# A change to a kernel

A Trainium2 kernel in Tile for eight cores. Each change is traced through the code before it is run; then its result is given, and at the end why.

## The inputs

From the reference program:

~~~python
kernel_name = 'mk_adaln_d1_jaxref_r8_90efab'
~~~

The reference program's inputs, by name, type and shape, before any split over the cores:

~~~text
L0_attn_x: bfloat16 [4, 1024, 128]
L0_attn_conv_w: bfloat16 [128, 1, 4]
L0_attn_conv_b: bfloat16 [128]
L0_attn_x_proj_dt_w: bfloat16 [64, 128]
L0_attn_dt_proj_w: bfloat16 [128, 64]
L0_attn_dt_proj_b: bfloat16 [128]
L0_attn_B_proj_w: bfloat16 [16, 128]
L0_attn_C_proj_w: bfloat16 [16, 128]
L0_attn_A_log: bfloat16 [128, 16]
L0_attn_D_param: bfloat16 [128]
L0_ffn_gate_w: bfloat16 [8, 128]
L0_ffn_gate_b: bfloat16 [8]
L0_ffn_w1: bfloat16 [8, 128, 176]
L0_ffn_b1: bfloat16 [8, 176]
L0_ffn_w3: bfloat16 [8, 128, 176]
L0_ffn_b3: bfloat16 [8, 176]
L0_ffn_w2: bfloat16 [8, 176, 128]
L0_ffn_b2: bfloat16 [8, 128]
L0_ffn_sw1: bfloat16 [128, 176]
L0_ffn_sb1: bfloat16 [176]
L0_ffn_sw3: bfloat16 [128, 176]
L0_ffn_sb3: bfloat16 [176]
L0_ffn_sw2: bfloat16 [176, 128]
L0_ffn_sb2: bfloat16 [128]
L0_c: bfloat16 [4, 128]
L0_wmod: bfloat16 [128, 768]
~~~

## The kernel

This version passes the check below.

~~~python
import ml_dtypes
import numpy as np
import concourse.bass as bass
import concourse.tile as tile
from concourse import mybir
from concourse.libnrt import (
    PhysicalAddress,
    get_dma_mask_from_physical,
    logical_to_physical_core_id,
)
F32 = mybir.dt.float32
F32R = mybir.dt.float32r
I32 = mybir.dt.int32
BF16 = mybir.dt.bfloat16
ACT = mybir.ActivationFunctionType
ALU = mybir.AluOpType
AX = mybir.AxisListType
POOL = mybir.EngineType.Pool
P = 128
NT = 4
T = 512
G = 16
E = 8
HP = 192
BP = {3, 5, 7, 9, 11, 13, 15}
CP = {0, 1, 2, 4, 5, 6, 8, 9, 10, 12, 13, 14}
GD = {7, 10}
MP = {3, 4, 5, 7, 8, 9}
QR = 16
def input_shard_spec():
    return {
        "L0_attn_x": (("core_a", "core_b"), None, None),
        "L0_c": (("core_a", "core_b"), None),
    }
def _constants():
    ident = np.eye(P)
    sel = np.broadcast_to(np.array([0.0, 1.0]), (P, 2))
    spread = np.zeros((P, P))
    for e in range(E):
        spread[e, e * QR : (e + 1) * QR] = 1.0
    return np.concatenate([ident, sel, spread], axis=1).astype(ml_dtypes.bfloat16)
def _route(arm, rank):
    src = int(arm) % 128
    lg = arm.logical - arm.logical % 8 + rank
    dst = logical_to_physical_core_id(lg, arm.node_id_4, trn_type="TRN2")
    pa = PhysicalAddress.from_phys(dst, node_id=arm.node_id_4)
    return pa, get_dma_mask_from_physical(src, dst)
def kernel(tc, ins, outs):
    nc = tc.nc
    I = {k.replace("L0_attn_", "a_").replace("L0_ffn_", "f_").replace("L0_", ""): v[tuple(slice(None) for _ in v.shape)] for k, v in ins.items()}
    out = outs[0]
    const_d = nc.inline_tensor(_constants(), name="const_tab")
    with (
        tc.sbuf_pool(name="const", bufs=1) as cp,
        tc.sbuf_pool(name="work", bufs=1) as wp,
        tc.sbuf_pool(name="scan", bufs=8) as sp,
        tc.psum_pool(name="psum", bufs=6) as pp,
        tc.psum_pool(name="psum_y", bufs=1) as py,
    ):
        E_ = mybir.EngineType
        half = nc.vector.snap(nc.vector.partition_id() % 2)
        carry = [cp.tile([P, 1], BF16, name=f"carry{q}") for q in range(G)]
        gather = [cp.tile([P, 8, 256], BF16, name=f"gather{k}") for k in range(2)]
        warm = cp.tile([P, T], BF16, name="warm")
        xh = cp.tile([P, P], BF16, name="xh")
        early = cp.tile([P, 1], BF16, name="early")
        with tc.manual_schedule(engines={E_.PE, E_.Activation, E_.DVE, E_.Pool}):
            nc.vector.memset(warm[:], 0.0)
            nc.vector.tensor_copy(early[:], warm[:, bass.ds(half, 1)])
            nc.vector.memset(xh[:], 1.0)
        for cq in carry:
            nc.vector.memset(cq[:], 0.0)
        for g in gather:
            nc.gpsimd.memset(g[:], 0.0)
        with tc.collective(
            replica_groups=[list(range(8))],
            shared_outs=[*(cq[:] for cq in carry), *(g[:] for g in gather)],
            sems=G + 4,
        ) as cc:
            for arm in tc.SwitchCoreId([POOL]):
                me = arm.logical % 8
                cc.wait_entry_barrier(synchronizes=[*(g[:] for g in gather), *(cq[:] for cq in carry)])
                if me % 2:
                    n = bin(_route(arm, me - 1)[1]).count("1")
                    for q in range(G):
                        cc.wait_inc(cc.sems[q], n, acquire=[carry[q][:]])
            with tc.manual_schedule(engines={E_.PE, E_.Activation, E_.DVE, E_.Pool}):
                _body(tc, nc, I, const_d, cp, wp, sp, pp, py, carry, gather, warm, xh, half, out, cc)
def _body(tc, nc, I, const_d, cp, wp, sp, pp, py, carry, gather, warm, xh, half, out, cc):
    V, S, GP, PE, SY = nc.vector, nc.scalar, nc.gpsimd, nc.tensor, nc.sync
    def ps(shape, dt=F32):
        return pp.tile(shape, dt, name="ps", tag="ps")
    def ct(shape, dt, name):
        return cp.tile(shape, dt, name=name)
    x = I["a_x"]
    const = ct([P, 258], BF16, "const")
    x_sb = ct([P, 2 * T], BF16, "x_sb")
    colb = ct([P, 4], BF16, "colb")
    rows = ct([40, P], BF16, "rows")
    wmod = ct([P, 6 * P], BF16, "wmod")
    convw = ct([P, 4], BF16, "convw")
    wx = ct([64, P], BF16, "wx")
    wdt = ct([P, 64], BF16, "wdt")
    alog = ct([P, 16], BF16, "alog")
    eps = ct([P, 1], F32, "eps")
    V.memset(eps[:], 1e-5)
    def warm_up(k, d=None):
        d = ps([P, T]) if d is None else d
        for _ in range(k):
            PE.matmul(d[:], warm[:, 0:P], warm[:], start=True, stop=True)
    d0 = ps([P, T])
    warm_up(9, d0)
    S.preload_act_table_set("natural_log_exp_and_others")
    S.dma_start(out=colb[:, 0:1], in_=I["c"][0, :].unsqueeze(1))
    S.dma_start(out=xh[0:3, :], in_=x[0, 509:512, :])
    S.dma_start(out=const[:], in_=const_d[:, :])
    SY.dma_start(
        out=x_sb[:].rearrange("p (s f) -> p s f", s=2),
        in_=x[0, :, :].rearrange("(s p j) d -> p s (j d)", s=2, j=NT),
    )
    SY.dma_start(out=wmod[:], in_=I["wmod"][:, :])
    SY.dma_start(out=alog[:], in_=I["a_A_log"][:, :])
    SY.dma_start(out=convw[:], in_=I["a_conv_w"][:, 0, :])
    SY.dma_start(out=colb[:, 1:2], in_=I["a_conv_b"].unsqueeze(1))
    SY.dma_start(out=wx[:], in_=I["a_x_proj_dt_w"][:, :])
    SY.dma_start(out=wdt[:], in_=I["a_dt_proj_w"][:, :])
    SY.dma_start(out=rows[0:16, :], in_=I["a_B_proj_w"][:, :])
    SY.dma_start(out=rows[16:32, :], in_=I["a_C_proj_w"][:, :])
    SY.dma_start(out=rows[32:40, :], in_=I["f_gate_w"][:, :])
    SY.dma_start(out=colb[:, 2:3], in_=I["a_dt_proj_b"].unsqueeze(1))
    SY.dma_start(out=colb[:, 3:4], in_=I["a_D_param"].unsqueeze(1))
    gateb = ct([P, E], BF16, "gateb")
    w1m = ct([P, E + 1, P], BF16, "w1m")
    w3m = ct([P, E + 1, P], BF16, "w3m")
    w1r = ct([P, 448], BF16, "w1r")
    w3r = ct([P, 448], BF16, "w3r")
    w2m = ct([P, E + 1, P], BF16, "w2m")
    w2r = ct([P, 4, P], BF16, "w2r")
    brow = ct([1, 2, 9 * 176 + 16], BF16, "brow")
    b2 = ct([E + 1, P], BF16, "b2")
    for i, n in ((0, "1"), (1, "3")):
        wm, wr = (w1m, w1r) if i == 0 else (w3m, w3r)
        wv = I["f_w" + n].rearrange("e d h -> d e h")
        SY.dma_start(out=wm[:, 0:E, :], in_=wv[:, :, 0:P])
        for q in range(3):
            SY.dma_start(
                out=wr[:, q * P : (q + 1) * P].rearrange("p (e r) -> p e r", e=E),
                in_=wv[:, :, P + QR * q : P + QR * (q + 1)],
            )
    for i, n in ((0, "1"), (1, "3")):
        SY.dma_start(out=brow[:, i, 0 : 8 * 176], in_=I["f_b" + n].rearrange("e h -> (e h)").unsqueeze(0))
        SY.dma_start(out=brow[:, i, 8 * 176 : 9 * 176], in_=I["f_sb" + n].unsqueeze(0))
    for i, n in ((0, "1"), (1, "3")):
        wm, wr = (w1m, w1r) if i == 0 else (w3m, w3r)
        SY.dma_start(out=wm[:, E, :], in_=I["f_sw" + n][:, 0:P])
        SY.dma_start(out=wr[:, 384:432], in_=I["f_sw" + n][:, P:176])
    for e in range(E):
        SY.dma_start(out=w2m[:, e, :], in_=I["f_w2"][e, 0:P, :])
    SY.dma_start(out=w2m[:, E, :], in_=I["f_sw2"][0:P, :])
    GP.memset(w2r[:, 3, :], 0.0)
    for lo in (0, 64):
        SY.dma_start(out=w2r[lo : lo + 48, 3, :], in_=I["f_sw2"][P:176, :])
    for q in range(3):
        SY.dma_start(out=w2r[:, q, :], in_=I["f_w2"][:, P + QR * q : P + QR * (q + 1), :])
    SY.dma_start(out=b2[0:E, :], in_=I["f_b2"][:, :])
    SY.dma_start(out=b2[E : E + 1, :], in_=I["f_sb2"].unsqueeze(0))
    SY.dma_start(out=gateb[:], in_=I["f_gate_b"].unsqueeze(0).to_broadcast([P, E]))
    ident = const[:, 0:128]
    sel = const[:, 128:130]
    sc = wp.tile([P, 2], F32, name="sc")
    s3 = wp.tile([P, 3], BF16, name="s3")
    st = wp.tile([P, 5, 6], F32, name="st")
    mv = wp.tile([P, 5, 2], F32, name="mv")
    ec = wp.tile([P, 1], F32, name="ec")
    S.activation(ec[:], colb[:, 0:1], ACT.Exp, scale=-1.0)
    nA = ct([P, G], F32, "nA")
    S.activation(nA[:], alog[:], ACT.Exp)
    split = [
        lambda: V.tensor_scalar(ec[:], ec[:], 1.0, None, ALU.add),
        lambda: V.reciprocal(ec[:], ec[:]),
        lambda: V.tensor_tensor(sc[:, 0:1], colb[:, 0:1], ec[:], ALU.mult),
        lambda: V.tensor_copy(s3[:, 0:1], sc[:, 0:1]),
        lambda: V.tensor_tensor(sc[:, 1:2], sc[:, 0:1], s3[:, 0:1], ALU.subtract),
        lambda: V.tensor_copy(s3[:, 1:2], sc[:, 1:2]),
        lambda: V.tensor_tensor(s3[:, 2:3], sc[:, 1:2], s3[:, 1:2], ALU.subtract),
    ]
    for j in range(4):
        V.bn_stats(st[:, j, :], x_sb[:, bass.ds(half * T + j * P, P)])
        if j:
            split[j - 1]()
    for j in range(4):
        V.bn_aggr(mv[:, j, :], st[:, j, :])
        split[j + 3]()
    def rstd_of(mv, n, name):
        v = wp.tile([P, n], F32, name=name + "v")
        S.activation(v[:], mv[:, :, 1], ACT.Ln, bias=eps[:])
        r = wp.tile([P, n], F32, name=name)
        S.activation(r[:], v[:], ACT.Exp, scale=-0.5)
        return r
    r1 = rstd_of(mv[:, 0:4, :], 4, "r1")
    V.bn_stats(st[:, 4, :], xh[:])
    V.bn_aggr(mv[:, 4, :], st[:, 4, :])
    r1h = rstd_of(mv[:, 4:5, :], 1, "r1h")
    x_my = ct([P, T], BF16, "x_my")
    V.tensor_copy(x_my[:], x_sb[:, bass.ds(half * T, T)])
    ident = const[:, 0:128]
    sel = const[:, 128:130]
    identr = ct([P, P], F32R, "identr")
    V.tensor_copy(identr[:], ident)
    identf = ct([P, P], F32, "identf")
    GP.tensor_copy(identf[:], ident)
    convf = wp.tile([P, 4], F32, name="convf")
    GP.tensor_copy(convf[:], convw[:])
    mask = ct([P, 1], F32, "mask")
    V.tensor_copy(mask[:], sel[:, bass.ds(half, 1)])
    mod_ps = ps([P, 5, 3])
    for i in range(5):
        PE.matmul(mod_ps[:, i, :], wmod[:, i * P : (i + 1) * P], s3[:], start=True, stop=True)
    gb_ps = ps([P, P])
    for i in range(3):
        PE.matmul(gb_ps[:], s3[:, i : i + 1].to_broadcast([P, P]), wmod[:, 5 * P :], start=(i == 0), stop=(i == 2))
    acc = [py.tile([P, 2, P], F32, name=f"acc{k}") for k in range(2)]
    def accm(j):
        return acc[j // 2][:, j % 2, :]
    for k in range(2):
        PE.matmul(
            acc[k][:],
            ident,
            x_my[:, 2 * k * P : (2 * k + 2) * P],
            start=True,
            stop=False,
            skip_group_check=True,
        )
    diagc = [ct([P, P], F32R, f"diagc{k}") for k in range(4)]
    for k in (3, 2, 1, 0):
        GP.tensor_scalar(diagc[k][:], identf[:], convf[:, k : k + 1], None, ALU.mult)
    mod = ct([P, 5], F32, "mod")
    sca1 = ct([P, 2], F32, "sca1")
    halo = ct([P, 2], F32, "halo")
    nm1 = wp.tile([P, 2], F32, name="nm1")
    V.scalar_tensor_tensor(nm1[:, 0:1], mv[:, 2:3, 0], -1.0, r1[:, 2:3], ALU.mult, ALU.mult)
    z = [wp.tile([P, P], F32R, name=f"z{j}") for j in range(5)]
    zf = [ps([P, T]) for _ in range(2)]
    zT = [t[:, 0 : 2 * P].rearrange("p (j d) -> p j d", j=2) for t in zf]
    zhT = ps([P, 4])
    warm_up(4, zf[0])
    hT = ct([P, T + 4], F32R, "hT")
    hv = hT[:, 4 : T + 4].rearrange("p (c j) -> p j c", j=NT)
    def norm1(j):
        V.tensor_scalar(
            z[j][:], x_my[:, j * P : (j + 1) * P], mv[:, j, 0:1], r1[:, j : j + 1], ALU.subtract, ALU.mult
        )
    norm1(0)
    S.activation(z[2][:], x_my[:, 2 * P : 3 * P], ACT.Identity, bias=nm1[:, 0:1], scale=r1[:, 2:3])
    V.scalar_tensor_tensor(nm1[:, 1:2], mv[:, 4:5, 0], -1.0, r1h[:], ALU.mult, ALU.mult)
    norm1(1)
    V.tensor_reduce(mod[:], mod_ps[:], AX.X, ALU.add)
    norm1(3)
    S.activation(z[4][:], xh[:], ACT.Identity, bias=nm1[:, 1:2], scale=r1h[:])
    for j in (0, 2, 1, 3):
        PE.matmul(zT[j // 2][:, j % 2, :], z[j][:], identr[:], start=True, stop=True)
    wr_ps = [ps([64, T]), ps([P, T])]
    wrv = [t[:].bitcast(BF16) for t in wr_ps]
    V.tensor_scalar(sca1[:, 0:1], mod[:, 1:2], 1.0, None, ALU.add)
    V.tensor_scalar(sca1[:, 1:2], mod[:, 4:5], 1.0, None, ALU.add)
    warm_up(2, wr_ps[1])
    PE.matmul(zhT[:], z[4][0:4, :], identr[0:4, 0:4], start=True, stop=True)
    PE.transpose(wrv[0][:, 0:P], wdt[:], ident)
    V.tensor_scalar(halo[:, 0:1], sca1[:, 0:1], mask[:], None, ALU.mult)
    V.tensor_scalar(halo[:, 1:2], mod[:, 0:1], mask[:], None, ALU.mult)
    V.tensor_scalar(hv[:, 0:2, :], zT[0], sca1[:, 0:1], mod[:, 0:1], ALU.mult, ALU.add)
    S.activation(hv[:, 2:4, :], zT[1], ACT.Identity, bias=mod[:, 0:1], scale=sca1[:, 0:1])
    S.preload_act_table_set("silu_and_others")
    V.tensor_scalar(hT[:, 1:4], zhT[:, 0:3], halo[:, 0:1], halo[:, 1:2], ALU.mult, ALU.add)
    wdtT = wp.tile([64, P], BF16, name="wdtT")
    V.tensor_copy(wdtT[:], wrv[0][:, 0:P])
    cols = ct([P, 4], F32, "cols")
    conv_b, dt_b, d_col = (cols[:, i : i + 1] for i in (1, 2, 3))
    V.tensor_copy(cols[:, 0:2], colb[:, 0:2])
    cv = ps([P, T])
    for k in (3, 2, 1, 0):
        PE.matmul(cv[:], diagc[k][:], hT[:, 1 + k : 1 + k + T], start=(k == 3), stop=(k == 0))
    m_ps = ps([P, T])
    PE.matmul(m_ps[:, 0:P], wx[:], wdtT[:], start=True, stop=True)
    PE.transpose(wrv[1][:, 0:40], rows[:], ident[0:40, 0:40])
    mg = ct([P, P], F32R, "mg")
    V.tensor_copy(mg[:], m_ps[:, 0:P])
    bcT = ct([P, 32], F32R, "bcT")
    V.tensor_copy(bcT[:], wrv[1][:, 0:32])
    xc = ct([P, T], F32R, "xc")
    S.activation(xc[:], cv[:], ACT.Silu, bias=conv_b)
    S.preload_act_table_set("softplus")
    gateT = ct([P, E], BF16, "gateT")
    V.tensor_copy(gateT[:], wrv[1][:, 32:40])
    V.tensor_copy(cols[:, 2:4], colb[:, 2:4])
    def clamp(dst, src, shape, name):
        sg = wp.tile(shape, F32, name=name + "_s")
        GP.tensor_scalar(sg[:], src, 0.0, 2.0, ALU.is_ge, ALU.mult)
        GP.tensor_scalar(sg[:], sg[:], -1.0, None, ALU.add)
        ab = wp.tile(shape, F32, name=name + "_a")
        GP.tensor_tensor(ab[:], src, sg[:], ALU.mult)
        GP.tensor_scalar(ab[:], ab[:], 0.25, None, ALU.max)
        GP.tensor_tensor(dst, ab[:], sg[:], ALU.mult)
    ga = ct([P, 1], F32, "ga")
    clamp(ga[:], mod[:, 2:3], [P, 1], "ga")
    diagd = ct([P, P], F32R, "diagd")
    dga = ct([P, 1], F32, "dga")
    GP.tensor_tensor(dga[:], ga[:], d_col, ALU.mult)
    GP.tensor_scalar(diagd[:], identf[:], dga[:], None, ALU.mult)
    gbr = wp.tile([P, P], F32, name="gbr")
    V.tensor_copy(gbr[:], gb_ps[:])
    gb = ct([P, P], BF16, "gb")
    clamp(gb[:], gbr[:], [P, P], "gb")
    b1c = ct([P, 2, 13], F32, "b1c")
    GP.memset(brow[:, :, 9 * 176 :], 0.0)
    GP.memset(w1r[:, 432:448], 0.0)
    GP.memset(w3r[:, 432:448], 0.0)
    rrow = ct([1, 2, 3, P], BF16, "rrow")
    for i in range(2):
        GP.tensor_copy(
            rrow[:, i, :, :].rearrange("p q (e r) -> p q e r", e=E),
            brow[:, i, 0 : 8 * 176].rearrange("p (e h) -> p e h", e=E)[:, :, P:176].rearrange(
                "p e (q r) -> p q e r", q=3
            ),
        )
    V.tensor_scalar(nA[:], nA[:], -1.0, None, ALU.mult)
    def brow_of(i, k):
        if k < 9:
            return brow[:, i, k * 176 : k * 176 + P]
        return rrow[:, i, k - 9, :] if k < 12 else brow[:, i, 8 * 176 + P :]
    rp = ps([P, T])
    warm_up(3, rp)
    PE.matmul(rp[:], mg[:], xc[:], start=True, stop=True)
    bc_ps = ps([P, NT, 32])
    for j in range(NT):
        PE.matmul(bc_ps[:, j, :], xc[:, j * P : (j + 1) * P], bcT[:], start=True, stop=True)
    dt = ct([P, T], BF16, "dt")
    S.activation(dt[:], rp[:], ACT.Softplus, bias=dt_b)
    S.preload_act_table_set("natural_log_exp_and_others")
    bc = ct([P, NT, 32], BF16, "bc")
    V.tensor_copy(bc[:], bc_ps[:])
    xg = ct([P, T], BF16, "xg")
    V.tensor_scalar(xg[:], xc[:], ga[:], None, ALU.mult)
    u = ct([P, T], BF16, "u")
    V.tensor_tensor(u[:], xg[:], dt[:], ALU.mult)
    bcast, av, bv, cv_ = {}, {}, {}, {}
    hs = {}
    def spread(n, halves=(0, 1), dummies=0):
        if n not in bcast:
            t32 = ps([P, T])
            warm_up(dummies, t32)
            bcast[n] = t32[:].bitcast(BF16).rearrange("p (i f) -> p i f", i=2)
        t = bcast[n]
        for i in halves:
            for j in range(NT):
                PE.transpose(
                    t[:, i, j * P : (j + 1) * P], bc[:, j, 16 * i + n : 16 * i + n + 1].to_broadcast([P, P]), ident
                )
        cv_[n] = t[:, 1, :]
    def decay(n):
        av[n] = sp.tile([P, T], BF16, name="a")
        S.activation(av[n][:], dt[:], ACT.Exp, scale=nA[:, n : n + 1])
    tbs = {}
    def keep_b(n):
        tbs[n] = sp.tile([P, T], BF16, name="tb")
        S.copy(tbs[n][:], bcast[n][:, 0, :])
    def drive(n):
        bv[n] = sp.tile([P, T], BF16, name="b")
        if n in BP:
            GP.tensor_tensor(bv[n][:], u[:], tbs[n][:], ALU.mult)
        else:
            V.tensor_tensor(bv[n][:], u[:], bcast[n][:, 0, :], ALU.mult)
    def keep_c(n):
        if n in CP:
            t = sp.tile([P, T], BF16, name="tcc")
            S.copy(t[:], bcast[n][:, 1, :])
            cv_[n] = t[:]
    def scan(n):
        hs[n] = sp.tile([P, T], BF16, name="h")
        V.tensor_tensor_scan(hs[n][:], av[n][:], bv[n][:], carry[n][:], ALU.mult, ALU.add)
    def send(n):
        for arm in tc.SwitchCoreId([POOL]):
            me = arm.logical % 8
            if me % 2 == 0:
                pa, m = _route(arm, me + 1)
                cc.remote_dma(
                    carry[n][:],
                    hs[n][:, T - 1 : T],
                    remote_sem=cc.sems[n],
                    pid=pa.pnc,
                    routing_id=pa.rid,
                    dma_engine_mask=m,
                )
    hcs = {}
    def combine(n):
        hcs[n] = sp.tile([P, T], BF16, name="hc")
        eng = GP if n in CP else V
        eng.tensor_tensor(hcs[n][:], hs[n][:], cv_[n], ALU.mult)
    def gather_y(n):
        for j in range(NT):
            PE.matmul(accm(j), hcs[n][:, j::NT], ident, start=False, stop=False, skip_group_check=True)
    def bias_columns():
        b1_ps = ps([P, T])
        bp = b1_ps[:, 0:26].rearrange("p (i k) -> p i k", i=2)
        for i in range(2):
            for k in range(13):
                for lo, hi in ((0, 64), (64, P)) if k == 12 else ((0, P),):
                    PE.matmul(bp[lo:hi, i, k : k + 1], brow_of(i, k), ident[0:1, 0:1], start=True, stop=True)
        return bp
    LA = 4
    for n in range(LA):
        spread(n)
    for j in range(NT):
        PE.matmul(accm(j), xc[:, j::NT], diagd[:], start=False, stop=False, skip_group_check=True)
    drive(0)
    decay(0)
    decay(1)
    keep_b(3)
    drive(1)
    drive(2)
    keep_c(0)
    scan(0)
    drive(3)
    for n in range(G):
        if n + 2 < G:
            decay(n + 2)
        if n:
            scan(n)
        if n + 3 < G and n + 3 not in BP:
            drive(n + 3)
        if n + LA < G:
            spread(n + LA, dummies=1)
        else:
            if n == 12:
                dw = ps([P, T])
                b1p = bias_columns()
            warm_up({12: 2, 13: 2, 14: 3, 15: 3}[n], dw)
        if n + 1 < G:
            keep_c(n + 1)
        if n + LA < G and n + LA in BP:
            keep_b(n + LA)
        if n >= 1 and n - 1 not in CP:
            combine(n - 1)
        send(n)
        if n and n + 3 < G and n + 3 in BP:
            drive(n + 3)
        if n in CP:
            combine(n)
        if n >= 3:
            gather_y(n - 3)
    gather_y(G - 3)
    warm_up(4, dw)
    gather_y(G - 2)
    combine(G - 1)
    gather_y(G - 1)
    gv_ = gb[:].unsqueeze(1)
    GP.tensor_tensor(w2m[:, 8:9, :], w2m[:, 8:9, :], gv_, ALU.mult)
    GP.tensor_tensor(w2r[:], w2r[:], gv_.to_broadcast([P, 4, P]), ALU.mult)
    GP.tensor_tensor(b2[:], b2[:], gb[0 : E + 1, :], ALU.mult)
    GP.tensor_tensor(w2m[:, 0:8, :], w2m[:, 0:8, :], gv_.to_broadcast([P, 8, P]), ALU.mult)
    warm_up(6, dw)
    st2 = wp.tile([P, NT, 6], F32, name="st2")
    mv2 = wp.tile([P, NT, 2], F32, name="mv2")
    rw = ct([P, NT, E + 2], BF16, "rw")
    r2 = []
    for k in range(2):
        for j in (2 * k, 2 * k + 1):
            V.bn_stats(st2[:, j, :], accm(j))
        for j in (2 * k, 2 * k + 1):
            V.bn_aggr(mv2[:, j, :], st2[:, j, :])
        r2.append(rstd_of(mv2[:, 2 * k : 2 * k + 2, :], 2, f"r2{k}"))
    GP.memset(rw[:], 1.0)
    V.tensor_copy(b1c[:], b1p)
    z2 = [wp.tile([P, P], BF16, name=f"z2{j}") for j in range(NT)]
    z2f = [ps([P, T]) for _ in range(2)]
    z2T = [t[:, 0:P].bitcast(BF16) for t in z2f]
    for j in range(NT):
        V.tensor_scalar(
            z2[j][:], accm(j), mv2[:, j, 0:1], r2[j // 2][:, j % 2 : j % 2 + 1], ALU.subtract, ALU.mult
        )
        PE.transpose(z2T[j // 2][:, (j % 2) * P : (j % 2 + 1) * P], z2[j][:], ident)
    h2 = ct([P, T], BF16, "h2")
    S.preload_act_table_set("silu_and_others")
    V.tensor_scalar(h2[:, 0:256], z2T[0], sca1[:, 1:2], mod[:, 3:4], ALU.mult, ALU.add)
    V.tensor_scalar(h2[:, 256:512], z2T[1], sca1[:, 1:2], mod[:, 3:4], ALU.mult, ALU.add)
    units = [8, 12, 9, 10, 11, 0, 1, 2, 3, 4, 5, 6, 7]
    NU = len(units)
    U = {}
    def cols_of(i):
        return T // 2 if units[i] == 12 else T
    def up(i):
        k = units[i]
        g3 = ps([P, T])
        g1 = ps([P, T])
        for g, wm, wr in ((g3, w3m, w3r), (g1, w1m, w1r)):
            if k < 9:
                PE.matmul(g[:], wm[:, k, :], h2[:], start=True, stop=True)
            elif k < 12:
                PE.matmul(g[:], wr[:, (k - 9) * P : (k - 8) * P], h2[:], start=True, stop=True)
            else:
                for q in range(2):
                    PE.matmul(
                        g[64 * q : 64 * q + 64, 0:256],
                        wr[:, 384:448],
                        h2[:, 256 * q : 256 * q + 256],
                        start=True,
                        stop=True,
                    )
        U[i] = [g1, g3]
    def evac(i):
        n = cols_of(i)
        t = sp.tile([P, T], BF16, name="g3s")
        c3 = b1c[:, 1, units[i] : units[i] + 1]
        if i in GD:
            V.tensor_scalar(t[:, 0:n], U[i][1][:, 0:n], c3, None, ALU.add)
        else:
            S.activation(t[:, 0:n], U[i][1][:, 0:n], ACT.Identity, bias=c3)
        U[i].append(t)
    def prod(i):
        k, n = units[i], cols_of(i)
        t = sp.tile([P, T], BF16, name="pr")
        V.scalar_tensor_tensor(t[:, 0:n], U[i][0][:, 0:n], b1c[:, 0, k : k + 1], U[i][2][:, 0:n], ALU.add, ALU.mult)
        U[i].append(t)
    def silu(i, part=None):
        n = cols_of(i)
        if not part:
            U[i].append(sp.tile([P, T], BF16, name="s"))
        w = slice(0, n) if part is None else slice(256 * part, 256 * part + 256)
        S.activation(U[i][4][:, w], U[i][3][:, w], ACT.Silu)
    rbm = {}
    def weigh(i, part=None):
        if i < 2:
            return
        k = units[i]
        if not part:
            U[i].append(sp.tile([P, T], BF16, name="s2"))
        w = slice(0, T) if part is None else slice(256 * part, 256 * part + 256)
        rb = rbm[k]
        (GP if i in MP else V).tensor_tensor(U[i][5][:, w], U[i][4][:, w], rb[:, w], ALU.mult)
    def down(i, part=None):
        k, t = units[i], U[i][-1]
        for j in range(NT) if part is None else (2 * part, 2 * part + 1):
            if k < 12:
                l, r = t[:, j * P : (j + 1) * P], w2m[:, k, :] if k < 9 else w2r[:, k - 9, :]
            else:
                lo = 64 * (j // 2)
                l, r = t[lo : lo + 64, (j % 2) * P : (j % 2 + 1) * P], w2r[lo : lo + 64, 3, :]
            PE.matmul(accm(j), l, r, start=False, stop=(i == NU - 1), skip_group_check=True)
    lg = ps([P, T])
    lgv = lg[:, 0 : NT * E].rearrange("p (j e) -> p j e", j=NT)
    g3a = ps([P, T])
    warm_up(1, lg)
    for q in range(2):
        PE.matmul(g3a[:, 256 * q : 256 * q + 256], w3m[:, E, :], h2[:, 256 * q : 256 * q + 256], start=True, stop=True)
        for j in (2 * q, 2 * q + 1):
            PE.matmul(lgv[:, j, :], h2[:, j * P : (j + 1) * P], gateT[:], start=True, stop=True)
    g1a = ps([P, T])
    PE.matmul(g1a[:], w1m[:, E, :], h2[:], start=True, stop=True)
    U[0] = [g1a, g3a]
    for i in range(1, 3):
        up(i)
    mx = wp.tile([P, NT], F32, name="mx")
    V.tensor_reduce(mx[:], lgv, AX.X, ALU.max)
    ex = wp.tile([P, NT, E], F32, name="ex")
    V.tensor_tensor(ex[:], lgv, mx[:].unsqueeze(2).to_broadcast([P, NT, E]), ALU.subtract)
    th = wp.tile([P, NT, E], F32, name="th")
    evac(0)
    S.activation(th[:], ex[:], ACT.Tanh, scale=0.5)
    for i in range(1, 3):
        evac(i)
    prod(0)
    silu(0)
    up(3)
    evac(3)
    dn = wp.tile([P, NT, E], F32, name="dn")
    V.tensor_scalar(dn[:], th[:], -1.0, 1.0, ALU.mult, ALU.add)
    V.tensor_scalar(th[:], th[:], 1.0, None, ALU.add)
    V.reciprocal(dn[:], dn[:])
    prod(1)
    silu(1)
    up(4)
    evac(4)
    V.tensor_tensor(ex[:], th[:], dn[:], ALU.mult)
    sm = wp.tile([P, NT], F32, name="sm")
    V.tensor_reduce(sm[:], ex[:], AX.X, ALU.add)
    prod(2)
    silu(2)
    up(5)
    evac(5)
    V.reciprocal(sm[:], sm[:])
    V.tensor_tensor(ex[:], ex[:], sm[:].unsqueeze(2).to_broadcast([P, NT, E]), ALU.mult)
    bi = wp.tile([P, NT, E], F32, name="bi")
    V.tensor_tensor(bi[:], ex[:], gateb[:].unsqueeze(1).to_broadcast([P, NT, E]), ALU.add)
    top = wp.tile([P, NT, 8], F32, name="top")
    for j in range(NT):
        V.max(top[:, j, :], bi[:, j, :])
    V.tensor_tensor(bi[:], bi[:], top[:, :, 1:2].to_broadcast([P, NT, E]), ALU.is_ge)
    V.tensor_tensor(rw[:, :, 0:E], ex[:], bi[:], ALU.mult)
    prod(3)
    rwT_ps = ps([P, T])
    rwTv = rwT_ps[:, 0 : T // 2].bitcast(BF16)
    warm_up(4, rwT_ps)
    for j in range(NT):
        PE.transpose(rwTv[0 : E + 1, j * P : (j + 1) * P], rw[:, j, 0 : E + 1], ident)
    rwT = wp.tile([E + 1, T], BF16, name="rwT")
    S.copy(rwT[:], rwTv[0 : E + 1, :])
    silu(3)
    rbr = ct([P, T], BF16, "rbr")
    rbr_ps = ps([P, T])
    warm_up(2, rbr_ps)
    PE.matmul(rbr_ps[:], const[0:E, 130:258], rwT[0:E, :], start=True, stop=True)
    S.copy(rbr[:], rbr_ps[:])
    for k in range(3):
        rbm[9 + k] = rbr
    for k in range(E):
        rbm[k] = ct([P, T], BF16, f"rb{k}")
        SY.dma_start(out=rbm[k][:], in_=rwT[k : k + 1, :].unsqueeze(1).to_broadcast([1, P, T]))
    weigh(3)
    prod(4)
    lag = {0: 6, 1: 6, 2: 7, 3: 7, 4: 8, 5: 9, 6: 10, 7: 11, 8: 12, 9: 14, 10: 12, 11: 13}
    for i in range(4, NU + 1):
        if i + 2 < NU:
            up(i + 2)
            evac(i + 2)
        if i < NU - 1:
            silu(i)
        if i + 1 < NU:
            prod(i + 1)
        if i == 4:
            weigh(2)
        if i in MP:
            weigh(i)
        if i > 4 and i - 1 not in MP and i < NU:
            weigh(i - 1)
        if i == NU - 1:
            for k in range(2):
                silu(i, k)
        for q in range(NU - 1):
            if lag[q] == i:
                down(q)
        if i == 7:
            for j in range(NT):
                PE.matmul(
                    accm(j), rwT[:, j * P : (j + 1) * P], b2[:], start=False, stop=False, skip_group_check=True
                )
    for k in range(2):
        weigh(NU - 1, k)
        down(9, k)
        down(NU - 1, k)
    o = [cp.tile([P, 256], BF16, name=f"o{k}") for k in range(2)]
    nc.vector.tensor_copy(o[0][:], acc[0][:].rearrange("p j d -> p (j d)"))
    nc.scalar.copy(o[1][:], acc[1][:].rearrange("p j d -> p (j d)"))
    gv = [g[:].rearrange("p (b s) f -> p b s f", s=2) for g in gather]
    for arm in tc.SwitchCoreId([POOL]):
        me = arm.logical % 8
        if me:
            pa, m = _route(arm, 0)
            for k in range(2):
                cc.remote_dma(
                    gather[k][:, me, :],
                    o[k][:],
                    remote_sem=cc.sems[G + 2 * k + me % 2],
                    pid=pa.pnc,
                    routing_id=pa.rid,
                    dma_engine_mask=m,
                )
        else:
            for k in range(2):
                for par in range(2):
                    rs = range(2 - par, 8, 2)
                    n = sum(bin(_route(arm, r)[1]).count("1") for r in rs)
                    cc.wait_inc(cc.sems[G + 2 * k + par], n, acquire=[gather[k][:, r, :] for r in rs])
    ov = out[:, :, :].rearrange("b (s p j) d -> p b s (j d)", s=2, j=NT)
    for k, q in ((0, nc.sync), (1, nc.scalar)):
        ok = ov[:, :, :, 256 * k : 256 * k + 256]
        q.dma_start(out=ok[:, 0, 0, :], in_=o[k][:])
        q.dma_start(out=ok[:, 1:4, 0, :], in_=gv[k][:, 1:4, 0, :])
        q.dma_start(out=ok[:, :, 1, :], in_=gv[k][:, :, 1, :])
~~~

## The check

Each version is built for the chip and then run in the instruction-level simulator with its race detector on. The run must end, and the outputs must be finite and agree with the reference within bounds. A version can fail by a data race, a semaphore race, a deadlock, NaN or inf, wrong values, a read of memory that it has not written, or a refusal by the build. The simulator fills memory that was never written with NaN and refuses most reads of bytes that still belong to an earlier tile. Tile gives a tile its slot at its first write; tiles of one tag take their slots in the order in which the code first writes them, while other ready work may be reordered; a deadlock over slots is found when the kernel is built. The race detector takes semaphore waits and drains, with what follows from them, as order. Queue order serves between TensorE's matmuls and transposes, except in the row-tile case below; on another engine it does not order a compute instruction's write after an earlier compute instruction's read, whatever the distance. It also counts as data races, when nothing orders them, two engines on one PSUM bank and 32-partition quadrant, reads included; two matmuls from different row tiles of one tiling mode into one bank and quadrant; and two Pool instructions in which different Q7 cores both read or both write the same 16 partitions, the cores being counted from each operand's start partition. A wait on an engine's compute instruction covers its earlier compute instructions. Most reads of SBUF or PSUM bytes last written under another tensor's name are refused, padding included.

## Change 1, to the kernel above

~~~diff
--- before.py
+++ after.py
@@ -29,16 +29,15 @@
 QR = 16
 def input_shard_spec():
     return {
-        "L0_attn_x": (("core_a", "core_b"), None, None),
+        "L0_attn_x": (("core_a", "core_b"), "hbm", None),
         "L0_c": (("core_a", "core_b"), None),
     }
 def _constants():
     ident = np.eye(P)
-    sel = np.broadcast_to(np.array([0.0, 1.0]), (P, 2))
     spread = np.zeros((P, P))
     for e in range(E):
         spread[e, e * QR : (e + 1) * QR] = 1.0
-    return np.concatenate([ident, sel, spread], axis=1).astype(ml_dtypes.bfloat16)
+    return np.concatenate([ident, spread], axis=1).astype(ml_dtypes.bfloat16)
 def _route(arm, rank):
     src = int(arm) % 128
     lg = arm.logical - arm.logical % 8 + rank
@@ -58,43 +57,41 @@
         tc.psum_pool(name="psum_y", bufs=1) as py,
     ):
         E_ = mybir.EngineType
-        half = nc.vector.snap(nc.vector.partition_id() % 2)
         carry = [cp.tile([P, 1], BF16, name=f"carry{q}") for q in range(G)]
         gather = [cp.tile([P, 8, 256], BF16, name=f"gather{k}") for k in range(2)]
         warm = cp.tile([P, T], BF16, name="warm")
-        xh = cp.tile([P, P], BF16, name="xh")
-        early = cp.tile([P, 1], BF16, name="early")
+        tail3 = cp.tile([P, 3], F32R, name="tail3")
         with tc.manual_schedule(engines={E_.PE, E_.Activation, E_.DVE, E_.Pool}):
             nc.vector.memset(warm[:], 0.0)
-            nc.vector.tensor_copy(early[:], warm[:, bass.ds(half, 1)])
-            nc.vector.memset(xh[:], 1.0)
+            nc.vector.memset(tail3[:].bitcast(F32), 0.0)
         for cq in carry:
             nc.vector.memset(cq[:], 0.0)
-        for g in gather:
-            nc.gpsimd.memset(g[:], 0.0)
+        nc.vector.memset(gather[0][:], 0.0)
+        nc.gpsimd.memset(gather[1][:], 0.0)
         with tc.collective(
             replica_groups=[list(range(8))],
-            shared_outs=[*(cq[:] for cq in carry), *(g[:] for g in gather)],
-            sems=G + 4,
+            shared_outs=[*(cq[:] for cq in carry), *(g[:] for g in gather), tail3[:]],
+            sems=G + 1,
         ) as cc:
             for arm in tc.SwitchCoreId([POOL]):
                 me = arm.logical % 8
-                cc.wait_entry_barrier(synchronizes=[*(g[:] for g in gather), *(cq[:] for cq in carry)])
+                cc.wait_entry_barrier(synchronizes=[*(g[:] for g in gather), *(cq[:] for cq in carry), tail3[:]])
                 if me % 2:
                     n = bin(_route(arm, me - 1)[1]).count("1")
+                    cc.wait_inc(cc.sems[G], n, acquire=[tail3[:]])
                     for q in range(G):
                         cc.wait_inc(cc.sems[q], n, acquire=[carry[q][:]])
             with tc.manual_schedule(engines={E_.PE, E_.Activation, E_.DVE, E_.Pool}):
-                _body(tc, nc, I, const_d, cp, wp, sp, pp, py, carry, gather, warm, xh, half, out, cc)
-def _body(tc, nc, I, const_d, cp, wp, sp, pp, py, carry, gather, warm, xh, half, out, cc):
+                _body(tc, nc, I, const_d, cp, wp, sp, pp, py, carry, gather, warm, tail3, out, cc)
+def _body(tc, nc, I, const_d, cp, wp, sp, pp, py, carry, gather, warm, tail3, out, cc):
     V, S, GP, PE, SY = nc.vector, nc.scalar, nc.gpsimd, nc.tensor, nc.sync
     def ps(shape, dt=F32):
         return pp.tile(shape, dt, name="ps", tag="ps")
     def ct(shape, dt, name):
         return cp.tile(shape, dt, name=name)
     x = I["a_x"]
-    const = ct([P, 258], BF16, "const")
-    x_sb = ct([P, 2 * T], BF16, "x_sb")
+    const = ct([P, 2 * P], BF16, "const")
+    x_my = ct([P, T], BF16, "x_my")
     colb = ct([P, 4], BF16, "colb")
     rows = ct([40, P], BF16, "rows")
     wmod = ct([P, 6 * P], BF16, "wmod")
@@ -112,12 +109,8 @@
     warm_up(9, d0)
     S.preload_act_table_set("natural_log_exp_and_others")
     S.dma_start(out=colb[:, 0:1], in_=I["c"][0, :].unsqueeze(1))
-    S.dma_start(out=xh[0:3, :], in_=x[0, 509:512, :])
     S.dma_start(out=const[:], in_=const_d[:, :])
-    SY.dma_start(
-        out=x_sb[:].rearrange("p (s f) -> p s f", s=2),
-        in_=x[0, :, :].rearrange("(s p j) d -> p s (j d)", s=2, j=NT),
-    )
+    SY.dma_start(out=x_my[:], in_=x[0, :, :].rearrange("(p j) d -> p (j d)", j=NT))
     SY.dma_start(out=wmod[:], in_=I["wmod"][:, :])
     SY.dma_start(out=alog[:], in_=I["a_A_log"][:, :])
     SY.dma_start(out=convw[:], in_=I["a_conv_w"][:, 0, :])
@@ -166,11 +159,10 @@
     SY.dma_start(out=b2[E : E + 1, :], in_=I["f_sb2"].unsqueeze(0))
     SY.dma_start(out=gateb[:], in_=I["f_gate_b"].unsqueeze(0).to_broadcast([P, E]))
     ident = const[:, 0:128]
-    sel = const[:, 128:130]
     sc = wp.tile([P, 2], F32, name="sc")
     s3 = wp.tile([P, 3], BF16, name="s3")
-    st = wp.tile([P, 5, 6], F32, name="st")
-    mv = wp.tile([P, 5, 2], F32, name="mv")
+    st = wp.tile([P, NT, 6], F32, name="st")
+    mv = wp.tile([P, NT, 2], F32, name="mv")
     ec = wp.tile([P, 1], F32, name="ec")
     S.activation(ec[:], colb[:, 0:1], ACT.Exp, scale=-1.0)
     nA = ct([P, G], F32, "nA")
@@ -185,7 +177,7 @@
         lambda: V.tensor_tensor(s3[:, 2:3], sc[:, 1:2], s3[:, 1:2], ALU.subtract),
     ]
     for j in range(4):
-        V.bn_stats(st[:, j, :], x_sb[:, bass.ds(half * T + j * P, P)])
+        V.bn_stats(st[:, j, :], x_my[:, j * P : (j + 1) * P])
         if j:
             split[j - 1]()
     for j in range(4):
@@ -198,21 +190,13 @@
         S.activation(r[:], v[:], ACT.Exp, scale=-0.5)
         return r
     r1 = rstd_of(mv[:, 0:4, :], 4, "r1")
-    V.bn_stats(st[:, 4, :], xh[:])
-    V.bn_aggr(mv[:, 4, :], st[:, 4, :])
-    r1h = rstd_of(mv[:, 4:5, :], 1, "r1h")
-    x_my = ct([P, T], BF16, "x_my")
-    V.tensor_copy(x_my[:], x_sb[:, bass.ds(half * T, T)])
     ident = const[:, 0:128]
-    sel = const[:, 128:130]
     identr = ct([P, P], F32R, "identr")
     V.tensor_copy(identr[:], ident)
     identf = ct([P, P], F32, "identf")
     GP.tensor_copy(identf[:], ident)
     convf = wp.tile([P, 4], F32, name="convf")
     GP.tensor_copy(convf[:], convw[:])
-    mask = ct([P, 1], F32, "mask")
-    V.tensor_copy(mask[:], sel[:, bass.ds(half, 1)])
     mod_ps = ps([P, 5, 3])
     for i in range(5):
         PE.matmul(mod_ps[:, i, :], wmod[:, i * P : (i + 1) * P], s3[:], start=True, stop=True)
@@ -236,13 +220,11 @@
         GP.tensor_scalar(diagc[k][:], identf[:], convf[:, k : k + 1], None, ALU.mult)
     mod = ct([P, 5], F32, "mod")
     sca1 = ct([P, 2], F32, "sca1")
-    halo = ct([P, 2], F32, "halo")
-    nm1 = wp.tile([P, 2], F32, name="nm1")
+    nm1 = wp.tile([P, 1], F32, name="nm1")
     V.scalar_tensor_tensor(nm1[:, 0:1], mv[:, 2:3, 0], -1.0, r1[:, 2:3], ALU.mult, ALU.mult)
-    z = [wp.tile([P, P], F32R, name=f"z{j}") for j in range(5)]
+    z = [wp.tile([P, P], F32R, name=f"z{j}") for j in range(NT)]
     zf = [ps([P, T]) for _ in range(2)]
     zT = [t[:, 0 : 2 * P].rearrange("p (j d) -> p j d", j=2) for t in zf]
-    zhT = ps([P, 4])
     warm_up(4, zf[0])
     hT = ct([P, T + 4], F32R, "hT")
     hv = hT[:, 4 : T + 4].rearrange("p (c j) -> p j c", j=NT)
@@ -252,11 +234,9 @@
         )
     norm1(0)
     S.activation(z[2][:], x_my[:, 2 * P : 3 * P], ACT.Identity, bias=nm1[:, 0:1], scale=r1[:, 2:3])
-    V.scalar_tensor_tensor(nm1[:, 1:2], mv[:, 4:5, 0], -1.0, r1h[:], ALU.mult, ALU.mult)
     norm1(1)
     V.tensor_reduce(mod[:], mod_ps[:], AX.X, ALU.add)
     norm1(3)
-    S.activation(z[4][:], xh[:], ACT.Identity, bias=nm1[:, 1:2], scale=r1h[:])
     for j in (0, 2, 1, 3):
         PE.matmul(zT[j // 2][:, j % 2, :], z[j][:], identr[:], start=True, stop=True)
     wr_ps = [ps([64, T]), ps([P, T])]
@@ -264,14 +244,23 @@
     V.tensor_scalar(sca1[:, 0:1], mod[:, 1:2], 1.0, None, ALU.add)
     V.tensor_scalar(sca1[:, 1:2], mod[:, 4:5], 1.0, None, ALU.add)
     warm_up(2, wr_ps[1])
-    PE.matmul(zhT[:], z[4][0:4, :], identr[0:4, 0:4], start=True, stop=True)
     PE.transpose(wrv[0][:, 0:P], wdt[:], ident)
-    V.tensor_scalar(halo[:, 0:1], sca1[:, 0:1], mask[:], None, ALU.mult)
-    V.tensor_scalar(halo[:, 1:2], mod[:, 0:1], mask[:], None, ALU.mult)
     V.tensor_scalar(hv[:, 0:2, :], zT[0], sca1[:, 0:1], mod[:, 0:1], ALU.mult, ALU.add)
     S.activation(hv[:, 2:4, :], zT[1], ACT.Identity, bias=mod[:, 0:1], scale=sca1[:, 0:1])
     S.preload_act_table_set("silu_and_others")
-    V.tensor_scalar(hT[:, 1:4], zhT[:, 0:3], halo[:, 0:1], halo[:, 1:2], ALU.mult, ALU.add)
+    GP.tensor_copy(hT[:, 1:4], tail3[:])
+    for arm in tc.SwitchCoreId([POOL]):
+        me = arm.logical % 8
+        if me % 2 == 0:
+            pa, m = _route(arm, me + 1)
+            cc.remote_dma(
+                tail3[:],
+                hT[:, T + 1 : T + 4],
+                remote_sem=cc.sems[G],
+                pid=pa.pnc,
+                routing_id=pa.rid,
+                dma_engine_mask=m,
+            )
     wdtT = wp.tile([64, P], BF16, name="wdtT")
     V.tensor_copy(wdtT[:], wrv[0][:, 0:P])
     cols = ct([P, 4], F32, "cols")
@@ -608,7 +597,7 @@
     rbr = ct([P, T], BF16, "rbr")
     rbr_ps = ps([P, T])
     warm_up(2, rbr_ps)
-    PE.matmul(rbr_ps[:], const[0:E, 130:258], rwT[0:E, :], start=True, stop=True)
+    PE.matmul(rbr_ps[:], const[0:E, P : 2 * P], rwT[0:E, :], start=True, stop=True)
     S.copy(rbr[:], rbr_ps[:])
     for k in range(3):
         rbm[9 + k] = rbr
@@ -659,7 +648,7 @@
                 cc.remote_dma(
                     gather[k][:, me, :],
                     o[k][:],
-                    remote_sem=cc.sems[G + 2 * k + me % 2],
+                    remote_sem=cc.sems[2 * k + me % 2],
                     pid=pa.pnc,
                     routing_id=pa.rid,
                     dma_engine_mask=m,
@@ -669,7 +658,7 @@
                 for par in range(2):
                     rs = range(2 - par, 8, 2)
                     n = sum(bin(_route(arm, r)[1]).count("1") for r in rs)
-                    cc.wait_inc(cc.sems[G + 2 * k + par], n, acquire=[gather[k][:, r, :] for r in rs])
+                    cc.wait_inc(cc.sems[2 * k + par], n, acquire=[gather[k][:, r, :] for r in rs])
     ov = out[:, :, :].rearrange("b (s p j) d -> p b s (j d)", s=2, j=NT)
     for k, q in ((0, nc.sync), (1, nc.scalar)):
         ok = ov[:, :, :, 256 * k : 256 * k + 256]
~~~

### Trace

1. Hunks in order.
   - Shard spec: `L0_attn_x` gains `"hbm"` on the sequence axis.
   - `_constants`: `sel` leaves, so the table is 256 columns wide.
   - Prologue: `half`, `xh`, `early` go. `tail3` [128,3] F32R arrives, zeroed on DVE. The `gather[0]` memset moves to DVE. `shared_outs` and the barrier list gain `tail3`. `sems` goes from 20 to 17. Odd cores get a wait on `cc.sems[G]`.
   - `_body`: `x_my` is loaded directly; `x_sb`, `sel`, `mask`, `halo`, `r1h`, `z[4]`, `zhT` go; `st`/`mv` shrink to 4 and `nm1` to one column.
   - New: `GP.tensor_copy(hT[:, 1:4], tail3[:])` and a remote send of `hT[:, T + 1 : T + 4]`.
   - `const[0:E, P : 2 * P]` replaces 130:258.
   - Gather semaphores become `cc.sems[2 * k + par]`.

2. Shard. Does each core get its own 512 tokens? Before, one core held 1024 tokens of its batch and took `half = partition_id() % 2`. The output view indexes `gather` as `(b s)`, s=2, so rank = 2b+s. `core_a` and `core_b` therefore account for rank//2, and the axis left over is rank parity. Whether it is called `"hbm"` is not printed; the Trainium skill's architecture overview says two NeuronCores, NC0+NC1 and so on, share an HBM stack, which matches parity. With it x is [1,512,128], and `(p j) d -> p (j d)` gives [128,512], equal to `x_my`. Partition p holds tokens 4p..4p+3, as the old `(s p j)` split did for one s. The values match under that reading.

3. Constant table. `ident` is columns 0:128 and `spread` 128:256; `const` is [128,256]. `const[0:E, 128:256]` is the old 130:258 block. Remaining `sel` uses: both aliases and the `mask` copy are removed. Closed.

4. Stale names. `half` was used in `early`, `x_sb` slices and `mask`, all removed; `_body`'s signature and call agree. `mv[:, 4]`, `st[:, 4]`, `nm1[:, 1:2]`, `z[4]`, `zhT` have no remaining reader: the transposes take j in (0,2,1,3), and `nm1[:, 0:1]` fits [P,1]. `x_my` is declared once, filled by the SY DMA before `bn_stats`, `norm1`, and the `acc` seed matmuls read it. Closed.

5. Halo columns. `hv = hT[:, 4 : T + 4]` as `(c j)`, so token t sits at column 4+t. Tokens 509, 510, 511 sit at 513, 514, 515, which is `T + 1 : T + 4`. The convolution reads `hT[:, 1 + k : 1 + k + T]`: k=0 starts at column 1 (token -3), k=3 ends at column 515. So columns 1:4 must hold the previous half's last three tokens. On odd cores they do, via `tail3`; on even cores `tail3` remains zero, matching the old mask of 0. The modulation is that of the same batch, so the sender's values equal what the receiver used to recompute. Column 0 is never read.

6. Who writes the sent bytes? 509 has j=1, written by `V.tensor_scalar(hv[:, 0:2, :]...)`; 510 and 511 have j=2,3, written by the `S.activation` on `hv[:, 2:4, :]`. Both precede the send in code and are tracked accesses to `hT`. `hT` lives in `cp` with bufs=1 and nothing rewrites columns 513:516 afterwards. The Pool copy writes 1:4, disjoint from all three. No race at the source.

7. Who writes `tail3`, and in what order? The DVE memset, through a same-size F32 bitcast, covers all 12 bytes per partition. The collective, with `tail3[:]` in `shared_outs`, and the sender's entry barrier wait place that memset before any peer's write. The odd core's `cc.wait_inc(cc.sems[G], n, acquire=[tail3[:]])` precedes the copy. n is the bit count of `_route(arm, me - 1)[1]`, and the sender passes its mask for `_route(arm, me + 1)`; the same pairing serves `carry`. One send occurs, so one wait of n is right. Index 16 lies within 17 semaphores.

8. Deadlock across cores? An odd Pool may sit at its first arm until sems 16 and 0..15 are all met. The even core's arm there holds only the barrier. It then copies zeros, waits for its own V and S writes of `hT`, and sends. Those writes need x, `mod`, `zT` and statistics, none produced by the Pool after the send, nor by an odd core. The later `send(n)` calls also need only local data. Core 0's last wait needs ranks 1..7, which need only their even neighbours. The chain ends.

9. Semaphore reuse. Do gather increments on sems 0..3 mix with carry increments? Carry sends come from even me and go to me+1, so they land only on cores 1,3,5,7. Gather sends go to rank 0 only. Core 0 never receives a carry and its first arm has no `wait_inc`. On core 0 sems[0] sees ranks 2,4,6 for k=0, sems[1] ranks 1,3,5,7, and sems[2], sems[3] the same for k=1. Could the waited value be offset by the odd arms' earlier waits on sems[0..3]? Four odd arms already wait n on the same `cc.sems[q]` in one switch, each meant for its own core, so accounting by core is what that code needs; the builder's tracking across two switches is not printed. No mixing found.

10. Legality of the float32r transfer. The Trainium skill's DMA page says a float32r destination always casts, and that a cast needs the GpSimd-issued form. The send sits in `tc.SwitchCoreId([POOL])`, like the other `cc.remote_dma` calls, but those carry BF16. The copy is float32r onto float32r of data already written as float32r, so values should stand. Both ends are [128,3] of one dtype. Whether the builder has a check against this for remote copies is not visible; it is a residual risk, not a finding.

11. The Pool copy. `tail3` and `hT` are SBUF; GpSimd may not touch PSUM and does not here. Output F32R from Pool already occurs in `diagc`, so the matmul's operand is still written as F32R. Both operands start at partition 0, so each Q7 core stays on its own 16 partitions; its neighbours, the `diagc` multiplies and the later clamps, touch other tiles. The `cv` matmuls follow the copy by tracked dependency.

12. `gather[0]` memset on DVE: Pool's barrier lists both gathers, so it crosses engines as the carry memsets do. Closed.

13. PSUM slots. Removing `zhT` drops one tile from tag `ps`, six slots. First writes now run `d0`, `mod_ps`, `gb_ps`, `zf0`, `zf1`, `wr_ps[1]`, `wr_ps[0]`, `cv`, `m_ps`. `gb_ps` stays live until `gbr`, which follows the `mg` copy on DVE. With slots taken from those free, `wr_ps[0]` takes `d0`'s, `cv` takes `mod_ps`'s after the reduce, and `m_ps` takes `zf0`'s after the `hv` write that `cv` already needs. A strict rotation would have put old `cv` on `gb_ps` and stalled the earlier version too. No cycle. SBUF shrinks.

14. Weighing. Nothing certain was found. The riskiest new access is the remote write into `tail3`, closed by `cc.wait_inc(cc.sems[G], n, acquire=[tail3[:]])` and by `tail3[:]` in `shared_outs` with the sender's entry barrier wait. What is left is the unseen float32r remote copy and the `"hbm"` name. The forecast is a pass.

Verdict before the run: it passes the check (chance of passing: 83 in 100).

### Result

The version passed the check.

## Why change 1 passed

A near version read memory that it had not written, or went out of bounds:

~~~text
concourse.bass_interp.WorkerFailure: Worker process crashed during simulation: 2 (exit code 1), 3 (exit code 1), 4 (exit code 1), 5 (exit code 1), 6 (exit code 1), 7 (exit code 1), 8 (exit code 1)
Worker 2 raised RuntimeError: Attempt to read data for sbuf tensor gather0_125 (id: 22) accessed memory that's uninitialized
(The other workers' errors are in this exception's `raised`, and on stderr.)
~~~

From that version to this one:

~~~diff
--- before.py
+++ after.py
@@ -67,4 +67,6 @@
         for cq in carry:
             nc.vector.memset(cq[:], 0.0)
+        nc.vector.memset(gather[0][:], 0.0)
+        nc.gpsimd.memset(gather[1][:], 0.0)
         with tc.collective(
             replica_groups=[list(range(8))],
~~~

The change could most easily have broken at the final output reads. Every core runs `q.dma_start(out=ok[:, 1:4, 0, :], in_=gv[k][:, 1:4, 0, :])` and `q.dma_start(out=ok[:, :, 1, :], in_=gv[k][:, :, 1, :])`, reading slots 2, 4, 6 and 1, 3, 5, 7 of both gather tiles. Yet the sends go only to rank 0 through `_route(arm, 0)`. On the other seven ranks no peer ever fills `gather[k]`; only a local memset gives those bytes a value. Change 1 rewrites that memset loop as `nc.vector.memset(gather[0][:], 0.0)` and `nc.gpsimd.memset(gather[1][:], 0.0)`, so both tiles remain fully written on all eight cores. `shared_outs` lists them, which with the sender's entry barrier wait orders the zeroing before a peer's write on rank 0.

The near version lacks exactly these two lines. Seven workers, 2 to 8, failed, and worker 2 names `gather0_125` as uninitialized. Worker 1 is not listed, so it is likely rank 0, whose slots 1 to 7 arrive by remote DMA and whose slot 0 is never read.

The deciding rule is the check's: a DMA's read of SBUF bytes never written fails. The message shows it applied.

On a chip. No chip run of this version is shown, and a pass in the simulator leaves that open.

The trace in hindsight. The forecast was right. Step 14 rested it on `tail3`; step 12 looked at the gather memsets only for ordering and never asked who reads the gathers on ranks 1 to 7. Step 8 reaches the right end by one false sentence: "an odd Pool may sit at its first arm until sems 16 and 0..15 are all met". `cc.wait_inc` there runs nothing and holds no engine; later accesses to `tail3` or `carry[q]` wait. Step 9 left the accounting across switches to unseen tracking; in fact arms may announce different totals, and the join pads the others to the largest. Step 2 guessed the meaning of `"hbm"` and step 10 left the float32r copy open; the pass settles that both build and simulate correctly.

To carry over. When the initialisation of a shared receive buffer is edited, list every core that reads it and every core that receives into it; each core that only reads needs its own local write first.
